# A change to a kernel

A Trainium2 kernel in raw Bass. Each change is traced through the code before it is run; then its result is given, and at the end why.

## The inputs

The reference program's inputs, by name, type and shape:

~~~text
x: float32 [8, 512, 256]
ctx_1024: float32 [8, 64, 256]
mask_BxSxS2_ff1: float32 [8, 512, 64]
L0_xattn_WQ: float32 [256, 256]
L0_xattn_bQ: float32 [256]
L0_xattn_WK: float32 [256, 256]
L0_xattn_bK: float32 [256]
L0_xattn_WV: float32 [256, 256]
L0_xattn_bV: float32 [256]
L0_xattn_Wp: float32 [256, 256]
L0_xattn_bp: float32 [256]
L0_ffn_W1: float32 [256, 1024]
L0_ffn_b1: float32 [1024]
L0_ffn_W2: float32 [1024, 256]
L0_ffn_b2: float32 [256]
L0_ffn_ln_gamma: float32 [256]
L0_ffn_ln_beta: float32 [256]
L0_ffn_Wr: float32 [256, 8]
L0_ffn_br: float32 [8]
~~~

## The kernel

This version passes the check below. Parts that the changes do not touch are left out, as marked.

~~~python
from contextlib import ExitStack
import concourse.bass as bass
from concourse import mybir
ALU = mybir.AluOpType
ACT = mybir.ActivationFunctionType
AX = mybir.AxisListType
F32 = mybir.dt.float32
F32R = mybir.dt.float32r
BF16 = mybir.dt.bfloat16
U16 = mybir.dt.uint16
U32 = mybir.dt.uint32
P = 128
EPS = 1e-5
SPARSITY = 0.1
SCALE = 0.8
BITS = (15, 16)
AHEAD = 3
class Signal:
    def __init__(self, handle, per):
        self.handle, self.per = handle, per
    def at(self, batch, count=None):
        return batch * self.per + (self.per if count is None else count)
def build_program(nc, x, ctx_in, mask, WQ, bQ, WK, bK, WV, bV, Wp, bp,
                  W1, b1, W2, b2, gamma, beta, Wr, br, out):
    B, S, D = x.shape
    CT = ctx_in.shape[1]
    F = W1.shape[1]
    E = Wr.shape[1]
    H = 16
    DK = D // H
    NT = S // P
    DC = D // P
    FC = F // P
    HH = H // 2
    R = S // H
    C = S // R
    CC = C // NT
    G = H // 2
    HG = H // 4
    KC = B * CT // P
    assert (P, DC, R * C, HH * DK, 2 * CT, HH * CT) == (128, 2, S, P, P, 512)
    def rank(n, top):
        k = max(1, int(n * SPARSITY / 2))
        return n - k + 1 if top else k
    RANKS = [rank(D * F, s % 2 == 0) for s in range(4)]
    NS = len(RANKS)
    BIAS_N = [(slice(0, FC), F), (slice(FC, FC + DC), D)]
    WN = D * F // P
    ctx = ExitStack()
    def sb(name, shape, dt=F32):
        return ctx.enter_context(nc.sbuf_tensor(name, shape, dt))
    def sig(name, per=1):
        return Signal(ctx.enter_context(nc.semaphore(name)), per)
    def sem(name):
        return ctx.enter_context(nc.semaphore(name))
    ps_s, ps_t, ps_y = (ctx.enter_context(nc.psum_tensor(f"ps_{n}", [P, 2, 512], F32)) for n in "sty")
    ps_h, ps_m = (ctx.enter_context(nc.psum_tensor(f"ps_{n}", [P, 512], F32)) for n in "hm")
    num = [ps_s[:, n, 0:DC * P].rearrange("p (c q) -> p c q", c=DC) for n in range(2)]
    raw = ps_t[:, 0, 0:NT * E]
    q_scr = nc.dram_tensor("q_scr", [B, H, 2, DK, C, R], F32, kind="Internal").ap()
    v_scr = nc.dram_tensor("v_scr", [B, CT, D], F32, kind="Internal").ap()
    k_scr = nc.dram_tensor("k_scr", [B, CT, D], F32, kind="Internal").ap()
    kh_scr = nc.dram_tensor("kh_scr", [B, 4 * DK, HG, 2, CT], F32, kind="Internal").ap()
    xt_scr = nc.dram_tensor("xt_scr", [B, P, DC * S], F32, kind="Internal").ap()
    acc_scr = nc.dram_tensor("acc_scr", [B, P, NT * (D + 1)], F32, kind="Internal").ap()
    def view(region, start, *shape):
        n = 1
        for d in shape:
            n *= d
        ap = region[:, start:start + n]
        if len(shape) == 1:
            return ap
        names = "abc"[:len(shape)]
        return ap.rearrange("p (" + " ".join(names) + ") -> p " + " ".join(names), **dict(zip(names[1:], shape[1:])))
    region_a = sb("region_a", [P, 6 * H * CT])
# ... lines 76 to 78 left out
    stage = view(region_a, 0, 4 * DC * D)
    ctxt = view(region_a, 4 * DC * D, KC, D)
    kv = view(region_a, 4 * DC * D + KC * D, 2, KC, D)
    kk = view(region_a, 4 * DC * D + 3 * KC * D, KC, D)
    sc = view(region_a, 0, 2, H * CT)
    pr = view(region_a, 2 * H * CT, 2, H * CT)
# ... lines 85 to 167 left out
    p0 = sb("p0", [P, NT])
    acc = sb("acc", [P, NT, D + 1])
    ld_w4 = [sem(f"ld_w{n}") for n in "qkvp"]
    ld_bq = sem("ld_bq")
    ld_route = sem("ld_route")
    ld_row = [sem(f"ld_row_{n}") for n in ("bk", "bv", "bp")]
    ld_ctx = sem("ld_ctx")
    ld_w = sem("ld_w12")
    ld_again = sem("ld_again")
    consts_ready = sem("consts_ready")
    eye_ready = sem("eye_ready")
    proj_hi = [sem(f"proj_hi_{n}") for n in "qkvp"]
    proj_lo = [sem(f"proj_lo_{n}") for n in "qkvp"]
    ctx_turned = sem("ctx_turned")
    ctx_hi = sem("ctx_hi")
    ctx_lo = sem("ctx_lo")
    kv_product = sem("kv_product")
    kv_biased = sem("kv_biased")
    kv_out = sem("kv_out")
    kk_in = sem("kk_in")
    k_turned = sem("k_turned")
    k_hi = sem("k_hi")
    k_lo = sem("k_lo")
    kh_out = sem("kh_out")
    bp_step = sem("bp_step")
    bp_ready = sem("bp_ready")
    w_hi = sem("w_hi")
    w_lo = sem("w_lo")
    route_w = sem("route_w")
    route_sum = sem("route_sum")
    route_ready = sem("route_ready")
    key_ready = sem("key_ready")
    state_ready = sem("state_ready")
    key_mark = sem("key_mark")
    thr_ready = sem("thr_ready")
    tier_step = sem("tier_step")
    pw_ready = sem("pw_ready")
    pw_hi = sem("pw_hi")
    pw_lo = sem("pw_lo")
    pb_ready = sem("pb_ready")
    ld_brow = sem("ld_brow")
    brow_abs = sem("brow_abs")
    bias_upto = sem("bias_upto")
    bias_order = sem("bias_order")
    bias_step = sem("bias_step")
    ind_ready = sig("ind_ready", 4)
    ind_counted = sig("ind_counted", 4)
    cnt_ready = sig("cnt_ready")
    total_ready = sig("total_ready")
    failed = sig("failed")
    lower_step = sig("lower_step")
    cand_step = sig("cand_step")
    x_in = sig("x_in", 16)
    xr_in = sig("xr_in", 16 * CC)
    keep_in = sig("keep_in", 16)
    mask_in = sig("mask_in", 16 * CC)
    v_in = sig("v_in", 32)
    k_in = sig("k_in", 16 * HH)
    q_out = sig("q_out", 2 * 16 * DC)
    q_in = sig("q_in", 2 * 16)
    ln = [dict(stats=sig(f"ln{n}_stats", NT), mean=sig(f"ln{n}_mean", NT), var=sig(f"ln{n}_var", 2),
               rstd=sig(f"ln{n}_rstd"), shift=sig(f"ln{n}_shift"), xhat=sig(f"ln{n}_xhat", NT)) for n in range(2)]
    xT_turned = sig("xT_turned")
    xT_hi = sig("xT_hi")
    xT_lo = sig("xT_lo")
    q_product = sig("q_product", DC)
    q_hi = sig("q_hi", DC)
    q_lo = sig("q_lo", DC)
    s_product = sig("s_product", NT * DC)
    s_masked = sig("s_masked", NT * DC)
    s_max = sig("s_max", NT)
    s_shifted = sig("s_shifted", NT)
    p_exp = sig("p_exp", NT)
    p_sum = sig("p_sum", NT)
    p_recip = sig("p_recip", NT)
    p_spread = sig("p_spread", NT)
    r_turned = sig("r_turned", NT)
    inv_ready = sig("inv_ready", NT)
    o_normed = sig("o_normed", NT)
    p_turned = sig("p_turned", NT)
    pT_ready = sig("pT_ready", NT)
    o_product = sig("o_product", NT)
    oT_hi = sig("oT_hi")
    oT_lo = sig("oT_lo")
    a_product = sig("a_product", 2)
    x2_ready = sig("x2_ready", 2)
    x2_turned = sig("x2_turned")
    x2T_ready = sig("x2T_ready")
    x2T_out = sig("x2T_out", 16)
    r_product = sig("r_product")
    r_var = sig("r_var", 3)
    r_rstd = sig("r_rstd")
    r_step = sig("r_step", 4)
    r_exp = sig("r_exp")
    r_sum = sig("r_sum", 3)
    r_probs = sig("r_probs", 2)
    ex = [dict(
        x2_hi=sig(f"e{e}_x2_hi"), x2_lo=sig(f"e{e}_x2_lo"),
        h_product=sig(f"e{e}_h_product", FC), gelu=sig(f"e{e}_gelu", FC),
        g_hi=sig(f"e{e}_g_hi", FC), g_lo=sig(f"e{e}_g_lo", FC),
        y_step=sig(f"e{e}_y_step", FC), y_biased=sig(f"e{e}_y_biased", DC),
        y_turned=sig(f"e{e}_y_turned"), mixed=sig(f"e{e}_mixed", NT),
        acc_io=sig(f"e{e}_acc_io", 16), out_io=sig(f"e{e}_out_io", 16 * CC)) for e in range(2)]
    xt_in = sig("xt_in", 16)
    def by_token(ap):
        return ap.rearrange("(j p) d -> p j d", p=P)
    def by_query(ap, cc):
        return ap.rearrange("(r j cc) d -> cc r j d", j=NT, cc=CC)[cc]
    def totals(k):
        return ps_m[:, (k + 1) * NS:(k + 2) * NS]
    def half(k):
        return float(2 ** (BITS[0] - 1 - k) if k < BITS[0] else 2 ** (sum(BITS) - 1 - k))
    def after(b):
        return min(b + 1, B - 1)
    def three(eng, out_ap, a, b, first=True, last=True):
        eng.matmul(out_ap, a[0], b[0], start=first, stop=False)
        eng.matmul(out_ap, a[0], b[1], start=False, stop=False)
        return eng.matmul(out_ap, a[1], b[0], start=False, stop=last)
    def hidden_in(e, b, f):
        return ps_t[:, 0, :] if (e or b == B - 1) and f % 2 else ps_h[:]
    def wait(eng, signal, batch, count=None):
        value = signal.at(batch, count)
        if value > 0:
            eng.wait_ge(signal.handle, value)
    SWITCH = (BITS[0] - AHEAD) // 4
    assert AHEAD + 4 * SWITCH == BITS[0] and 3 * (B - SWITCH) + 1 == BITS[1]
    def step_of(i, rnd):
        return (AHEAD + 4 * i) if rnd == 0 else (BITS[0] - 3 * SWITCH) + 3 * i
    def pipeline(body, between, last_expert):
        body(0, 0, first=True)
        for i in range(1, SWITCH):
            body(i, 0)
        between()
        for i in range(SWITCH, B - 1):
            body(i, 1)
        body(B - 1, 1, last=True)
        last_expert()
    block = ctx.enter_context(nc.Block())
    @block.sync
    def _(sp):
        def load_x(b):
            wait(sp, ln[0]["xhat"], b - 1)
            sp.dma_start(xa[:], by_token(x[b])).then_inc(x_in.handle, 16)
        def load_residual(b):
            wait(sp, ln[1]["xhat"], b - 1)
            wait(sp, keep_in, b - 1)
            for cc in range(CC):
                sp.dma_start(x2[cc * R:(cc + 1) * R], by_query(x[b], cc)).then_inc(xr_in.handle, 16)
        def store_queries(b):
            for n, split in enumerate((q_hi, q_lo)):
                wait(sp, split, b)
                for m in range(DC):
                    sp.dma_start(q_scr[b, :, n].rearrange("h d c r -> (d c) h r")[m * P:(m + 1) * P],
                                 qn[n][:, m, :].rearrange("p (h r) -> p h r", r=R).bitcast(F32)).then_inc(q_out.handle, 16)
        def load_queries(b):
            wait(sp, q_out, b)
            wait(sp, s_product, b - 1)
            for n in range(2):
                sp.dma_start(qs[:, 2 * n:2 * n + 2].bitcast(F32),
                             q_scr[b, 8 * n:8 * n + 8].rearrange("(g h) n d c r -> (h n d) g (c r)", h=4)).then_inc(q_in.handle, 16)
        def load_context(b):
            wait(sp, s_product, b - 1)
            for h in range(4):
                for n in range(2):
                    row = (2 * h + n) * DK
                    sp.dma_start(kbd[row:row + DK, :, :, CT * h:CT * h + CT].rearrange("p g n k -> p (g n) k").bitcast(F32),
                                 kh_scr[b, DK * h:DK * h + DK].rearrange("d g n k -> d (g n) k")).then_inc(k_in.handle, 16)
            wait(sp, s_masked, b - 1)
            for cc in range(CC):
                sp.dma_start(mk[cc * R:(cc + 1) * R], by_query(mask[b], cc)).then_inc(mask_in.handle, 16)
            wait(sp, o_product, b - 1)
            for o in range(2):
                sp.dma_start(vbd[CT * o:CT * o + CT, :, DK * o:DK * o + DK],
                             v_scr[b].rearrange("t (c d) -> (t c) d", d=DK).rearrange("(g o k) d -> o k g d", k=CT, o=2)[o]).then_inc(v_in.handle, 16)
        def load_w(n, w):
            sp.dma_start(view(region_a, n * DC * D, DC, D), w.rearrange("(c p) n -> p c n", p=P)).then_inc(ld_w4[n], 16)
        def load_row(n, v):
            sp.dma_start(rows[:, n, :], v.rearrange("(a d) -> a d", a=1).to_broadcast([P, D])).then_inc(ld_row[n], 16)
        with nc.allow_non_contiguous_dma(reason="small vectors laid out by partition"):
            sp.dma_start(ctxt[:], ctx_in.rearrange("b t d -> (b t) d").rearrange("(k p) d -> p k d", p=P)).then_inc(ld_ctx, 16)
            load_w(1, WK)
            load_row(0, bK)
            load_w(2, WV)
            load_x(0)
            load_row(1, bV)
            load_w(0, WQ)
            for m in range(DC):
                sp.dma_start(bq[:, m:m + 1], bQ.rearrange("(c d a) -> d c a", d=DK, a=1)[m * (DK // DC):(m + 1) * (DK // DC)]).then_inc(ld_bq, 16)
            sp.dma_start(wraw[:, 0].rearrange("p (c f) -> p c f", c=DC), W1.rearrange("(c p) f -> p c f", p=P)).then_inc(ld_w, 16)
            sp.dma_start(bias[:, 0, 0:FC], b1.rearrange("(c p) -> p c", p=P)).then_inc(ld_w, 16)
            sp.dma_start(bias[:, 0, FC:FC + DC], b2.rearrange("(c p) -> p c", p=P)).then_inc(ld_w, 16)
            sp.dma_start(wraw[:, 1].rearrange("p (c d) -> p c d", c=FC), W2.rearrange("(c p) d -> p c d", p=P)).then_inc(ld_w, 16)
            load_row(2, bp)
            load_w(3, Wp)
            sp.dma_start(brow[:, 0:F], b1.rearrange("(a d) -> a d", a=1).to_broadcast([P, F])).then_inc(ld_brow, 16)
            sp.dma_start(brow[:, F:F + D], b2.rearrange("(a d) -> a d", a=1).to_broadcast([P, D])).then_inc(ld_brow, 16)
            sp.dma_start(gam[:], gamma.rearrange("(c p) -> p c", p=P)).then_inc(ld_route, 16)
            sp.dma_start(bet[:], beta.rearrange("(c p) -> p c", p=P)).then_inc(ld_route, 16)
            sp.dma_start(wr[:], Wr.rearrange("(c p) e -> p c e", p=P)).then_inc(ld_route, 16)
            sp.dma_start(brb[:], br.rearrange("(a e) -> a e", a=1).to_broadcast([P, E])).then_inc(ld_route, 16)
        sp.wait_ge(kv_biased, KC)
        sp.dma_start(k_scr.rearrange("b t d -> (b t) d").rearrange("(k p) d -> p k d", p=P), kv[:, 0]).then_inc(kv_out, 16)
        load_x(1)
        sp.wait_ge(kv_out, 16)
        for b in range(B):
            sp.dma_start(kk[CT * (b % 2):CT * (b % 2) + CT, b // 2].rearrange("k (h d) -> k h d", d=DK),
                         k_scr[b].rearrange("t (c d) -> (t c) d", d=DK).rearrange("(h k) d -> k h d", k=CT)).then_inc(kk_in, 16)
        sp.wait_ge(kv_biased, 2 * KC)
        sp.dma_start(v_scr.rearrange("b t d -> (b t) d").rearrange("(k p) d -> p k d", p=P), kv[:, 1]).then_inc(kv_out, 16)
        store_queries(0)
        sp.wait_ge(k_lo, 1)
        for n in range(2):
            for c in range(DC):
                for a in range(2):
                    sp.dma_start(kh_scr[:, :, 2 * c + a, n].rearrange("b p k -> p b k"),
                                 kT[n][64 * a:64 * a + 64, c].rearrange("p (b k) -> p b k", k=CT).bitcast(F32)).then_inc(kh_out, 16)
        load_queries(0)
        sp.wait_ge(kh_out, 16 * 2 * 2 * DC)
        sp.wait_ge(kv_out, 32)
        sp.wait_ge(eye_ready, 3)
        load_context(0)
        def put_expert(b):
            wait(sp, ex[0]["mixed"], b)
            sp.dma_start(acc_scr[b], acc[:].rearrange("p t d -> p (t d)")).then_inc(ex[0]["acc_io"].handle, 16)
        def body(i, rnd, first=False, last=False):
            if i + 2 < B:
                load_x(i + 2)
            load_residual(i)
            if not last:
                store_queries(i + 1)
                load_queries(i + 1)
                load_context(i + 1)
            else:
                wait(sp, o_product, i)
                sp.dma_start(wagain[:, 0].rearrange("p (c f) -> p c f", c=DC), W1.rearrange("(c p) f -> p c f", p=P)).then_inc(ld_again, 16)
                sp.dma_start(wagain[:, 1].rearrange("p (c d) -> p c d", c=FC), W2.rearrange("(c p) d -> p c d", p=P)).then_inc(ld_again, 16)
            wait(sp, x2T_ready, i)
            sp.dma_start(xt_scr[i], x2T.rearrange("p c s -> p (c s)")).then_inc(x2T_out.handle, 16)
            wait(sp, x2_ready, i)
            wait(sp, ex[0]["mixed"], i - 1)
            sp.dma_start(keep[:], x2[:]).then_inc(keep_in.handle, 16)
            if not first:
                put_expert(i - 1)
        def last_expert():
            wait(sp, x2T_out, B - 1)
            load_batch(0)
            put_expert(B - 1)
        s = ex[1]
        def load_batch(b):
            if b == 0:
                wait(sp, ex[0]["x2_lo"], B - 1)
                wait(sp, r_product, B - 1)
            else:
                wait(sp, s["x2_lo"], b - 1)
            sp.dma_start(x2T.rearrange("p c s -> p (c s)"), xt_scr[b]).then_inc(xt_in.handle, 16)
        def load_acc(b):
            wait(sp, s["out_io"], b - 1)
            sp.dma_start(acc[:].rearrange("p t d -> p (t d)"), acc_scr[b]).then_inc(s["acc_io"].handle, 16)
        def store(b):
            wait(sp, s["mixed"], b)
            for cc in range(CC):
                sp.dma_start(by_query(out[b], cc), acc[cc * R:(cc + 1) * R, :, 0:D]).then_inc(s["out_io"].handle, 16)
        pipeline(body, lambda: None, last_expert)
        wait(sp, ex[0]["acc_io"], B - 1)
        load_acc(0)
        for b in range(1, B):
            load_batch(b)
            store(b - 1)
            load_acc(b)
        store(B - 1)
        wait(sp, ex[1]["out_io"], B - 1)
    @block.tensor
    def _(pe):
        def w_of(n, c, cols):
            return [w[:, n, c, cols] for w in wqp]
        def turn_queries_input(b):
            wait(pe, ln[0]["xhat"], b)
            wait(pe, inv_ready, b - 1)
            for c in range(DC):
                for t in range(NT):
                    mm = pe.transpose(ps_t[:, c, t * P:(t + 1) * P], xh[0][:, t, c * P:(c + 1) * P], ident[:])
            mm.then_inc(xT_turned.handle, 1)
        def queries(b, m):
            wait(pe, xT_hi, b)
            wait(pe, xT_lo, b)
            for c in range(DC):
                mm = three(pe, ps_t[:, m, :], w_of(0, c, slice(m * P, (m + 1) * P)),
                           [t[:, c, :] for t in xhT], c == 0, c == DC - 1)
            mm.then_inc(q_product.handle, 1)
        def scores(b, j):
            if j == 0:
                wait(pe, q_in, b)
                wait(pe, k_in, b)
                wait(pe, x2T_ready, b - 1)
            for g4 in range(HG):
                if j and g4 % 2 == 0:
                    wait(pe, s_masked, b, DC * (j - 1) + g4 // 2 + 1)
                dst = ps_s[:, g4 // 2, (g4 % 2) * 4 * CT:(g4 % 2 + 1) * 4 * CT]
                pe.matmul(dst, qs[:, g4, j * P:(j + 1) * P], kbd[:, g4, 0], start=True, stop=False)
                mm = pe.matmul(dst, qs[:, g4, j * P:(j + 1) * P], kbd[:, g4, 1], start=False, stop=True)
                if g4 % 2:
                    mm.then_inc(s_product.handle, 1)
        def turn_probs(b, j):
            wait(pe, p_exp, b, j + 1)
            if j == 0:
                wait(pe, r_step, b - 1, 1)
                if b == 0:
                    pe.wait_ge(route_ready, 1)
            else:
                wait(pe, pT_ready, b, j)
                if j >= 2:
                    wait(pe, inv_ready, b, j - 1)
            for n in range(G):
                mm = pe.transpose(ps_t[:, n // 4, (n % 4) * P:(n % 4 + 1) * P], pr[:, j % 2, n * P:(n + 1) * P], ident[:])
            mm.then_inc(p_turned.handle, 1)
        def turn_recips(b, j):
            wait(pe, p_spread, b, j + 1)
            wait(pe, pT_ready, b, min(j + 2, NT))
            if j == NT - 1:
                wait(pe, inv_ready, b, j)
            for c in range(DC):
                mm = pe.transpose(ps_t[:, 0, c * P:(c + 1) * P], rsx[:, j % 2, c * P:(c + 1) * P], ident[:])
            mm.then_inc(r_turned.handle, 1)
        def values(b, j):
            wait(pe, pT_ready, b, j + 1)
            if j == 0:
                wait(pe, v_in, b)
                wait(pe, s_masked, b)
            elif j >= 2:
                wait(pe, o_normed, b, j - 1)
            for n in range(G):
                quarter = 32 * (n % 4)
                mm = pe.matmul(num[j % 2][quarter:quarter + 32, n // 4, :], vbd[:, n, :],
                               pT[:, j % 2, n * P:(n + 1) * P], start=True, stop=True)
            mm.then_inc(o_product.handle, 1)
        def project(b, n):
            wait(pe, oT_hi, b)
            wait(pe, oT_lo, b)
            if b == 0:
                pe.wait_ge(bp_ready, 4)
            for t in (2 * n, 2 * n + 1):
                dst = ps_s[:, t // 2, (t % 2) * D:(t % 2) * D + D]
                pe.matmul(dst, one_row[:], bp_row[:], start=True, stop=False)
                for c in range(DC):
                    mm = three(pe, dst, [o[:, c, t * P:(t + 1) * P] for o in oT], w_of(1, c, slice(0, D)), False, c == DC - 1)
                if t % 2:
                    mm.then_inc(a_product.handle, 1)
        def turn_x2(b):
            wait(pe, ln[1]["xhat"], b)
            wait(pe, x2_ready, b)
            for c in range(DC):
                for t in range(NT):
                    mm = pe.transpose(ps_s[:, c, t * P:(t + 1) * P], xh[1][:, t, c * P:(c + 1) * P], ident[:])
            mm.then_inc(x2_turned.handle, 1)
        def router(b):
            wait(pe, x2T_ready, b)
            wait(pe, q_hi, after(b))
            wait(pe, q_lo, after(b))
            wait(pe, inv_ready, b)
            for t in range(NT):
                for c in range(DC):
                    mm = pe.matmul(raw[:, t * E:(t + 1) * E], x2T[:, c, t * P:(t + 1) * P], gw[:, c, :],
                                   start=c == 0, stop=c == DC - 1)
            mm.then_inc(r_product.handle, 1)
        def hidden(e, b, f):
            s = ex[e]
            alone = e or b == B - 1
            if f == 0:
                if e == 0 and b == 0:
                    pe.wait_ge(w_lo, 2)
                wait(pe, s["x2_hi"], b)
                wait(pe, s["x2_lo"], b)
                wait(pe, s["g_hi"], b - 1)
            elif f >= 2 or not alone:
                wait(pe, s["g_hi"], b, f - 1 if alone else f)
            for c in range(DC):
                mm = three(pe, hidden_in(e, b, f), [w[:, c * F + f * P:c * F + (f + 1) * P] for w in w1s],
                           [t[:, c, :] for t in x2s], c == 0, c == DC - 1)
            mm.then_inc(s["h_product"].handle, 1)
        def output(e, b, f):
            s = ex[e]
            if f == 0:
                wait(pe, s["y_biased"], b - 1)
                if e == 0:
                    wait(pe, s["mixed"], b - 1)
            wait(pe, s["g_lo"], b, f + 1)
            for m in range(DC):
                mm = three(pe, ps_y[:, m, :], [w[:, f * D + m * P:f * D + (m + 1) * P] for w in w2s],
                           [t[:, f % 4, :] for t in gs], f == 0, f == FC - 1)
            mm.then_inc(s["y_step"].handle, 1)
        def turn_y(e, b, dst):
            s = ex[e]
            wait(pe, s["y_biased"], b)
            if e == 1 and b == 0:
                wait(pe, ex[0]["mixed"], B - 1)
            wait(pe, s["mixed"], b - 1)
            for t in range(NT):
                for c in range(DC):
                    mm = pe.transpose(dst[:, t // 2, (t % 2) * D + c * P:(t % 2) * D + (c + 1) * P],
                                      yT[:, c, t * P:(t + 1) * P], ident[:])
            mm.then_inc(s["y_turned"].handle, 1)
        def count(k, pair):
            for s in (2 * pair, 2 * pair + 1):
                wait(pe, ind_ready, k, s + 1)
                for c in range(WN // P):
                    mm = pe.matmul(ps_m[:, s:s + 1], ind[s % 2][:, c * P:(c + 1) * P], ones_bf[:, 0:1],
                                   start=c == 0, stop=c == WN // P - 1)
                mm.then_inc(ind_counted.handle, 1)
        def total(k):
            wait(pe, cnt_ready, k)
            pe.matmul(totals(k), ones[:], cnt[:], start=True, stop=True).then_inc(total_ready.handle, 1)
        def keys_values(n, dst):
            pe.wait_ge(proj_lo[n + 1], 1)
            for k in range(KC):
                for c in range(DC):
                    mm = three(pe, dst[:, k // 2, (k % 2) * D:(k % 2) * D + D],
                               [t[:, c, k * P:(k + 1) * P] for t in cT], [w[:, n, c, :] for w in wkv],
                               c == 0, c == DC - 1)
                mm.then_inc(kv_product, 1)
        def step(k):
            count(k, 0)
            count(k, 1)
            total(k)
        pe.wait_ge(ld_ctx, 16)
        pe.wait_ge(eye_ready, 1)
        for c in range(DC):
            for k in range(KC):
                mm = pe.transpose(ps_y[:, c, k * P:(k + 1) * P], ctxt[:, k, c * P:(c + 1) * P], ident[:])
        mm.then_inc(ctx_turned, 1)
        pe.wait_ge(ctx_lo, 1)
        keys_values(0, ps_s)
        turn_queries_input(0)
        keys_values(1, ps_y)
        pe.wait_ge(proj_lo[0], 1)
        queries(0, 0)
        queries(0, 1)
        pe.wait_ge(kk_in, 16 * B)
        for c in range(DC):
            for k in range(KC):
                mm = pe.transpose(ps_s[:, c, k * P:(k + 1) * P], kk[:, k, c * P:(c + 1) * P], ident[:])
        mm.then_inc(k_turned, 1)
        pe.wait_ge(consts_ready, 5)
        for k in range(AHEAD):
            step(k)
        pe.wait_ge(route_w, 2 * DC)
        wait(pe, q_hi, 0)
        wait(pe, q_lo, 0)
        for c in range(DC):
            mm = pe.matmul(raw[:, 0:E], ones[:], bw[:, c, :], start=c == 0, stop=c == DC - 1)
        mm.then_inc(route_sum, 1)
        pe.wait_ge(proj_lo[3], 1)
        pe.wait_ge(k_lo, 1)
        scores(0, 0)
        scores(0, 1)
        scores(0, 2)
        def body(i, rnd, first=False, last=False):
            k = step_of(i, rnd)
            turn_probs(i, 0)
            scores(i, 3)
            turn_probs(i, 1)
            values(i, 0)
            turn_recips(i, 0)
            turn_probs(i, 2)
            values(i, 1)
            turn_recips(i, 1)
            values(i, 2)
            count(k, 0)
            turn_probs(i, 3)
            count(k, 1)
            turn_recips(i, 2)
            if not first:
                hidden(0, i - 1, 0)
            turn_recips(i, 3)
            total(k)
            if not last:
                turn_queries_input(i + 1)
            values(i, 3)
            count(k + 1, 0)
            if not first:
                hidden(0, i - 1, 1)
            count(k + 1, 1)
            if not last:
                queries(i + 1, 0)
            if not first:
                output(0, i - 1, 0)
                hidden(0, i - 1, 2)
            if not last:
                queries(i + 1, 1)
            project(i, 0)
            total(k + 1)
            if not first:
                hidden(0, i - 1, 3)
            project(i, 1)
            if not first:
                hidden(0, i - 1, 4)
                output(0, i - 1, 1)
            count(k + 2, 0)
            if not first:
                output(0, i - 1, 2)
            count(k + 2, 1)
            if not first:
                hidden(0, i - 1, 5)
            total(k + 2)
            turn_x2(i)
            if not first:
                output(0, i - 1, 3)
                hidden(0, i - 1, 6)
            if rnd == 0 or last:
                count(k + 3, 0)
            if not last:
                scores(i + 1, 0)
            router(i)
            if not first:
                hidden(0, i - 1, 7)
            if rnd == 0 or last:
                count(k + 3, 1)
            if not first:
                output(0, i - 1, 4)
            if rnd == 0 or last:
                total(k + 3)
            if not first:
                output(0, i - 1, 5)
            if not last:
                scores(i + 1, 1)
            if not first:
                output(0, i - 1, 6)
                output(0, i - 1, 7)
            if not last:
                scores(i + 1, 2)
            if not first:
                turn_y(0, i - 1, ps_y)
        def expert_alone(e, b, before_turn=None):
            for f in range(FC):
                hidden(e, b, f)
                if f == 1 and before_turn is not None:
                    before_turn()
                if f == 3 and e == 1 and b == 0:
                    pe.wait_ge(pw_lo, 2)
                if f >= 3:
                    output(e, b, f - 3)
            for f in range(FC - 3, FC):
                output(e, b, f)
        def last_expert():
            expert_alone(0, B - 1)
            turn_y(0, B - 1, ps_s)
        pipeline(body, lambda: None, last_expert)
        pe.wait_ge(pw_lo, 1)
        wait(pe, ex[0]["g_hi"], B - 1)
        expert_alone(1, 0)
        for b in range(1, B):
            expert_alone(1, b, lambda: turn_y(1, b - 1, ps_s))
        turn_y(1, B - 1, ps_s)
    @block.scalar
    def _(act):
        def high_queries_input(b):
            wait(act, xT_turned, b)
            wait(act, q_product, b - 1)
            act.activation(xhT[0][:], ps_t[:], ACT.Copy).then_inc(xT_hi.handle, 1)
        def high_queries(b):
            wait(act, q_out, b - 1)
            for m in range(DC):
                wait(act, q_product, b, m + 1)
                act.activation(qn[0][:, m, :], ps_t[:, m, :], ACT.Identity, bias=bq[:, m:m + 1]).then_inc(q_hi.handle, 1)
        def probs(b, j):
            wait(act, s_shifted, b, j + 1)
            wait(act, p_turned, b if j >= 2 else b - 1, j - 1 if j >= 2 else j + 3)
            wait(act, p_sum, b if j >= 2 else b - 1, j - 1 if j >= 2 else j + 3)
            act.activation(pr[:, j % 2, :], sc[:, j % 2, :], ACT.Exp).then_inc(p_exp.handle, 1)
        def turned(b, j):
            wait(act, p_turned, b, j + 1)
            wait(act, o_product, b if j >= 2 else b - 1, j - 1 if j >= 2 else j + 3)
            act.activation(pT[:, j % 2, :], ps_t[:].rearrange("p a b -> p (a b)"), ACT.Copy).then_inc(pT_ready.handle, 1)
        def keep_recips(b, j):
            wait(act, r_turned, b, j + 1)
            wait(act, o_normed, b if j >= 2 else b - 1, j - 1 if j >= 2 else j + 3)
            act.activation(inv[:, j % 2].rearrange("p c q -> p (c q)"), ps_t[:, 0, 0:DC * P], ACT.Copy).then_inc(inv_ready.handle, 1)
        def normalise(n, b, src):
            s = ln[n]
            wait(act, s["shift"], b)
            wait(act, xT_turned if n == 0 else x2_turned, b - 1)
            for t in range(NT):
                act.activation(xh[n][:, t, :], src[:, t, :], ACT.Identity, bias=shiftby[n][:, t:t + 1],
                               scale=rstd[n][:, t:t + 1]).then_inc(s["xhat"].handle, 1)
        def high_output(b):
            wait(act, o_normed, b)
            wait(act, a_product, b - 1)
            act.activation(oT[0], oTf[:], ACT.Copy).then_inc(oT_hi.handle, 1)
        def copy_x2(b):
            wait(act, x2_turned, b)
            wait(act, x2T_out, b - 1)
            wait(act, r_product, b - 1)
            wait(act, ex[0]["x2_lo"], b - 1)
            act.activation(x2T, ps_s[:], ACT.Copy).then_inc(x2T_ready.handle, 1)
        def router_exp(b):
            wait(act, r_step, b)
            act.activation(lt[:], lg[:], ACT.Exp).then_inc(r_exp.handle, 1)
        def gelu(e, b, f):
            s = ex[e]
            wait(act, s["h_product"], b, f + 1)
            wait(act, s["g_lo"], b if f >= 4 else b - 1, f - 3 if f >= 4 else f + 5)
            act.activation(g[:, f % 4, :], hidden_in(e, b, f), ACT.Gelu_apprx_tanh,
                           bias=bias[:, e, f:f + 1]).then_inc(s["gelu"].handle, 1)
            wait(act, s["y_step"], b if f >= 4 else b - 1, f - 3 if f >= 4 else f + 5)
            act.activation(gs[0][:, f % 4, :], hidden_in(e, b, f), ACT.Gelu_apprx_tanh,
                           bias=bias[:, e, f:f + 1]).then_inc(s["g_hi"].handle, 1)
        def bias_y(e, b):
            s = ex[e]
            wait(act, s["y_step"], b)
            wait(act, s["y_turned"], b - 1)
            for m in range(DC):
                act.activation(yT[:, m, :], ps_y[:, m, :], ACT.Identity,
                               bias=bias[:, e, FC + m:FC + m + 1]).then_inc(s["y_biased"].handle, 1)
        def high_x2(b):
            wait(act, x2T_ready, b)
            wait(act, ex[0]["h_product"], b - 1)
            act.activation(x2s[0][:], x2T, ACT.Copy).then_inc(ex[0]["x2_hi"].handle, 1)
        def weights_free():
            act.wait_ge(w_lo, 2)
            act.wait_ge(key_ready, 4)
        def order_bias(c):
            if c == 0:
                act.wait_ge(brow_abs, 2)
            part = slice(0, F) if c < FC else slice(F, F + D)
            row = brow[:, part]
            if c:
                act.wait_ge(bias_order, 2 * min(c, DC) + max(c - DC, 0) if c < FC else 2 * (c - FC))
            act.activation(seen[1][:, part], row, ACT.Sign, bias=sabs[:, c:c + 1], scale=-1.0,
                           accum_out=order[:, c:c + 1]).then_inc(bias_order, 1)
        act.wait_ge(ctx_turned, 1)
        act.activation(cT[0], ps_y[:], ACT.Copy).then_inc(ctx_hi, 1)
        normalise(0, 0, xa)
        high_queries_input(0)
        act.wait_ge(ld_bq, 16 * DC)
        high_queries(0)
        act.wait_ge(k_turned, 1)
        act.activation(kT[0], ps_s[:], ACT.Copy).then_inc(k_hi, 1)
        act.wait_ge(ld_w, 64)
        for n, ws in enumerate((w1s, w2s)):
            act.activation(ws[0][:], wraw[:, n, :], ACT.Copy).then_inc(w_hi, 1)
        normalise(0, 1, xa)
        probs(0, 0)
        probs(0, 1)
        def body(i, rnd, first=False, last=False):
            turned(i, 0)
            turned(i, 1)
            probs(i, 2)
            keep_recips(i, 0)
            turned(i, 2)
            probs(i, 3)
            keep_recips(i, 1)
            turned(i, 3)
            keep_recips(i, 2)
            keep_recips(i, 3)
            if not first:
                gelu(0, i - 1, 0)
            if not last:
                high_queries_input(i + 1)
            if not first:
                gelu(0, i - 1, 1)
            high_output(i)
            if not first:
                gelu(0, i - 1, 2)
            if not last:
                high_queries(i + 1)
            if not first:
                gelu(0, i - 1, 3)
            if first:
                weights_free()
            if not first:
                gelu(0, i - 1, 4)
            order_bias(i)
            normalise(1, i, x2)
            if not first:
                gelu(0, i - 1, 5)
            copy_x2(i)
            if not first:
                gelu(0, i - 1, 6)
            high_x2(i)
            if not first:
                gelu(0, i - 1, 7)
            if i < DC:
                order_bias(FC + i)
            if not last:
                probs(i + 1, 0)
            router_exp(i)
            if i + 2 < B:
                normalise(0, i + 2, xa)
            if not first:
                bias_y(0, i - 1)
            if not last:
                probs(i + 1, 1)
        def last_expert():
            for f in range(FC):
                gelu(0, B - 1, f)
            bias_y(0, B - 1)
        pipeline(body, lambda: None, last_expert)
        act.wait_ge(pb_ready, 1)
        wait(act, ex[0]["g_lo"], B - 1)
        wait(act, ex[0]["y_step"], B - 1)
        wait(act, ex[0]["y_turned"], B - 1)
        for b in range(B):
            for f in range(FC):
                gelu(1, b, f)
            bias_y(1, b)
    @block.gpsimd
    def _(pool):
        pool.memset(ident[:], 0.0).then_inc(consts_ready, 1)
        pool.wait_ge(consts_ready, 1)
        pool.affine_select(out=ident[:], in_=ident[:], compare_op=ALU.not_equal, fill=1.0, base=0,
                           pattern=[[-1, P]], channel_multiplier=1).then_inc(eye_ready, 1)
        pool.memset(ones[:], 1.0).then_inc(consts_ready, 1)
        pool.memset(ones_bf[:], 1.0).then_inc(consts_ready, 1)
        pool.memset(mhalf[:], -0.5).then_inc(consts_ready, 1)
        pool.memset(epsb[:], EPS).then_inc(consts_ready, 1)
        pool.memset(vbd[:], 0.0).then_inc(eye_ready, 1)
        pool.memset(kbd[:].rearrange("p g n k -> p (g n k)").bitcast(F32), 0.0).then_inc(eye_ready, 1)
        pool.memset(one_row[:].bitcast(F32), 0.0).then_inc(bp_step, 1)
        pool.memset(bp_row[:].bitcast(F32), 0.0).then_inc(bp_step, 1)
        pool.wait_ge(bp_step, 2)
        for n, row in enumerate((0, 32)):
            pool.memset(one_row[row:row + 1, :].bitcast(F32), 1.0).then_inc(bp_ready, 1)
            pool.wait_ge(bp_ready, n + 1)
        def rsqrt(n, b):
            s = ln[n]
            wait(pool, s["var"], b)
            pool.tensor_tensor(rstd[n][:], var[n][:], mhalf[:], ALU.pow).then_inc(s["rstd"].handle, 1)
            wait(pool, s["rstd"], b)
            pool.tensor_tensor(shiftby[n][:], nmean[n][:], rstd[n][:], ALU.mult).then_inc(s["shift"].handle, 1)
        def spread(b, j):
            wait(pool, p_recip, b, j + 1)
            wait(pool, r_turned, b if j >= 2 else b - 1, j - 1 if j >= 2 else j + 3)
            pool.tensor_copy(rsx[:, j % 2, :].rearrange("p (h d) -> p h d", d=DK),
                             rs[:, j % 2, :].unsqueeze(2).to_broadcast([P, H, DK])).then_inc(p_spread.handle, 1)
        def shift(b, j):
            wait(pool, s_max, b, j + 1)
            m = sc[:, j % 2, :].rearrange("p (h k) -> p h k", k=CT)
            pool.tensor_tensor(m, m, mx[:, j % 2, :].unsqueeze(2).to_broadcast([P, H, CT]), ALU.subtract).then_inc(s_shifted.handle, 1)
        def router_rsqrt(b):
            wait(pool, r_step, b - 1, 1)
            pool.tensor_tensor(rvar[:], rstd[1][:], rstd[1][:], ALU.mult).then_inc(r_var.handle, 1)
            wait(pool, r_var, b, 1)
            pool.tensor_tensor(rvar[:], rvar[:], mv[1][:, :, 1], ALU.mult).then_inc(r_var.handle, 1)
            wait(pool, r_var, b, 2)
            pool.tensor_tensor(rvar[:], rvar[:], epsb[:], ALU.add).then_inc(r_var.handle, 1)
            wait(pool, r_var, b)
            pool.tensor_tensor(rrstd[:], rvar[:], mhalf[:], ALU.pow).then_inc(r_rstd.handle, 1)
        def low_part(e, b, f):
            s = ex[e]
            wait(pool, s["g_hi"], b, f + 1)
            wait(pool, s["y_step"], b if f >= 4 else b - 1, f - 3 if f >= 4 else f + 5)
            pool.tensor_tensor(gs[1][:, f % 4, :], g[:, f % 4, :], gs[0][:, f % 4, :].bitcast(F32), ALU.subtract).then_inc(s["g_lo"].handle, 1)
# ... lines 919 to 953 left out
        def last_expert():
            for f in range(FC):
                low_part(0, B - 1, f)
        pipeline(body, lambda: None, last_expert)
    @block.vector
    def _(dve):
        def split(dst, src, hi_signal, hi_value, lo_signal):
            dve.tensor_copy(dst[0], src).then_inc(hi_signal, 1)
            dve.wait_ge(hi_signal, hi_value)
            dve.tensor_tensor(dst[1], src, dst[0].bitcast(F32), ALU.subtract).then_inc(lo_signal, 1)
# ... lines 964 to 976 left out
        def low_queries_input(b):
            wait(dve, xT_hi, b)
            dve.tensor_tensor(xhT[1][:], ps_t[:], xhT[0][:].bitcast(F32), ALU.subtract).then_inc(xT_lo.handle, 1)
        def low_queries(b):
            for m in range(DC):
                wait(dve, q_hi, b, m + 1)
                dve.scalar_tensor_tensor(qn[1][:, m, :], ps_t[:, m, :], bq[:, m:m + 1], qn[0][:, m, :].bitcast(F32),
                                         ALU.add, ALU.subtract).then_inc(q_lo.handle, 1)
        def low_x2(b):
            wait(dve, ex[0]["x2_hi"], b)
            dve.tensor_tensor(x2s[1][:], x2T, x2s[0][:].bitcast(F32), ALU.subtract).then_inc(ex[0]["x2_lo"].handle, 1)
        def mask_scores(b, j):
            m = sc[:, j % 2, :].rearrange("p (h k) -> p h k", k=CT)
            if j == 0:
                wait(dve, mask_in, b)
            wait(dve, p_exp, b if j >= 2 else b - 1, j - 1 if j >= 2 else j + 3)
            for n in range(DC):
                wait(dve, s_product, b, DC * j + n + 1)
                dve.tensor_tensor(m[:, n * HH:(n + 1) * HH], ps_s[:, n, :].rearrange("p (h k) -> p h k", k=CT),
                                  mk[:, j, :].unsqueeze(1).to_broadcast([P, HH, CT]), ALU.mult).then_inc(s_masked.handle, 1)
            wait(dve, s_masked, b, DC * (j + 1))
            wait(dve, s_shifted, b if j >= 2 else b - 1, j - 1 if j >= 2 else j + 3)
            dve.tensor_reduce(mx[:, j % 2, :], m, AX.X, ALU.max).then_inc(s_max.handle, 1)
        def sum_probs(b, j):
            wait(dve, p_exp, b, j + 1)
            dve.tensor_reduce(den[:, j % 2, :], pr[:, j % 2, :].rearrange("p (h k) -> p h k", k=CT), AX.X, ALU.add).then_inc(p_sum.handle, 1)
            wait(dve, p_sum, b, j + 1)
            wait(dve, p_spread, b if j >= 2 else b - 1, j - 1 if j >= 2 else j + 3)
            dve.reciprocal(rs[:, j % 2, :], den[:, j % 2, :]).then_inc(p_recip.handle, 1)
        def divide(b, j):
            wait(dve, o_product, b, j + 1)
            wait(dve, inv_ready, b, j + 1)
            if j == 0:
                wait(dve, oT_hi, b - 1)
                wait(dve, oT_lo, b - 1)
            dve.tensor_tensor(oTf[:, :, j * P:(j + 1) * P], num[j % 2], inv[:, j % 2], ALU.mult).then_inc(o_normed.handle, 1)
        def low_output(b):
            wait(dve, oT_hi, b)
            dve.tensor_tensor(oT[1], oTf[:], oT[0].bitcast(F32), ALU.subtract).then_inc(oT_lo.handle, 1)
        def add_residual(b):
            wait(dve, xr_in, b)
            for n in range(2):
                wait(dve, a_product, b, n + 1)
                half_x2 = x2[:, 2 * n:2 * n + 2, :].rearrange("p t d -> p (t d)")
                dve.tensor_tensor(half_x2, ps_s[:, n, :], half_x2, ALU.add).then_inc(x2_ready.handle, 1)
            wait(dve, x2_ready, b)
        def split_x2(b):
            wait(dve, xt_in, b)
            if b == 0:
                wait(dve, ex[0]["h_product"], B - 1)
            else:
                wait(dve, ex[1]["h_product"], b - 1)
            split([t[:] for t in x2s], x2T, ex[1]["x2_hi"].handle, ex[1]["x2_hi"].at(b), ex[1]["x2_lo"].handle)
        def over(ap):
            return ap.unsqueeze(2).to_broadcast([P, NT, E])
        def logits(b):
            wait(dve, r_product, b)
            wait(dve, r_rstd, b)
            dve.tensor_tensor(lg[:], raw.rearrange("p (t e) -> p t e", e=E), over(rrstd[:]), ALU.mult).then_inc(r_step.handle, 1)
            wait(dve, r_step, b, 1)
            dve.tensor_tensor(lg[:], lg[:], rc[:].unsqueeze(1).to_broadcast([P, NT, E]), ALU.add).then_inc(r_step.handle, 1)
            wait(dve, r_step, b, 2)
            dve.tensor_reduce(lmx[:], lg[:], AX.X, ALU.max).then_inc(r_step.handle, 1)
            wait(dve, r_step, b, 3)
            dve.tensor_tensor(lg[:], lg[:], over(lmx[:]), ALU.subtract).then_inc(r_step.handle, 1)
        def probabilities(b):
            wait(dve, r_exp, b)
            dve.tensor_reduce(s8[:], lt[:], AX.X, ALU.add).then_inc(r_sum.handle, 1)
            dve.tensor_reduce(s7[:], lt[:, :, 1:E], AX.X, ALU.add).then_inc(r_sum.handle, 1)
            wait(dve, r_sum, b, 2)
            dve.reciprocal(s8[:], s8[:]).then_inc(r_sum.handle, 1)
            wait(dve, r_sum, b)
            wait(dve, ex[0]["acc_io"], b - 1)
            dve.tensor_tensor(p0[:], lt[:, :, 0], s8[:], ALU.mult).then_inc(r_probs.handle, 1)
            dve.tensor_tensor(acc[:, :, D], s7[:], s8[:], ALU.mult).then_inc(r_probs.handle, 1)
# ... lines 1052 to 1064 left out
        def halfword(ap, upper):
            return ap.bitcast(U16).rearrange("p (n two) -> p n two", two=2)[:, :, upper]
        key_of = [[0, 0, 1, 1], [0, 2, 1, 3]]
        def compare(k, pair, rnd):
            if pair == 0:
                wait(dve, cand_step, k - 1)
            for s in (2 * pair, 2 * pair + 1):
                wait(dve, ind_counted, k if s >= 2 else k - 1, s - 1 if s >= 2 else s + 3)
                dve.tensor_scalar(ind[s % 2][:], key[:, key_of[rnd][s], :], cand[:, s:s + 1], None, ALU.is_le).then_inc(ind_ready.handle, 1)
        def counts(k):
            wait(dve, lower_step, k - 1)
            dve.tensor_scalar(lower[:], cand[:], -half(k) / 2 if half(k) > 1 else 0.0, None, ALU.add).then_inc(lower_step.handle, 1)
            wait(dve, ind_counted, k)
            wait(dve, total_ready, k - 1)
            dve.tensor_copy(cnt[:], ps_m[:, 0:NS]).then_inc(cnt_ready.handle, 1)
        def decide(k):
            wait(dve, total_ready, k)
            dve.tensor_tensor(fail[:, k, :], totals(k), ranks[:], ALU.is_lt).then_inc(failed.handle, 1)
            wait(dve, failed, k)
            wait(dve, lower_step, k)
            dst = cand if half(k) > 1 else prefix
            dve.scalar_tensor_tensor(dst[:], fail[:, k, :], half(k), lower[:], ALU.mult, ALU.add).then_inc(cand_step.handle, 1)
        def rank_bias(c):
            if c == 0:
                dve.wait_ge(brow_abs, 2)
            part = slice(0, F) if c < FC else slice(F, F + D)
            row = brow[:, part]
            if c:
                dve.wait_ge(bias_upto, 2 * min(c, DC) + max(c - DC, 0) if c < FC else 2 * (c - FC))
            dve.tensor_scalar(seen[0][:, part], row, sabs[:, c:c + 1], None, ALU.is_le, ALU.add,
                              accum_out=upto[:, c:c + 1]).then_inc(bias_upto, 1)
        def start_round(bits):
            dve.memset(cand[:], float(2 ** (bits - 1) - 1)).then_inc(state_ready, 1)
# ... lines 1098 to 1121 left out
        def lower_keys():
            for n in range(2):
                dve.tensor_copy(key[:, 2 + n, :], halfword(wraw[:, n, :], 0)).then_inc(key_ready, 1)
        def step(k, rnd):
            compare(k, 0, rnd)
            compare(k, 1, rnd)
            counts(k)
            decide(k)
# ... lines 1130 to 1142 left out
        def bias_context(n, src, row):
            dve.wait_ge(ld_row[n], 16)
            for k in range(KC):
                dve.wait_ge(kv_product, n * KC + 2 * (k // 2) + 2)
                dve.tensor_tensor(kv[:, n, k, :], src[:, k // 2, (k % 2) * D:(k % 2) * D + D], row, ALU.add).then_inc(kv_biased, 1)
        split_projection(1, [w[:, 0] for w in wkv])
        dve.wait_ge(ctx_hi, 1)
# ... lines 1150 to 1250 left out
        def perturb(dst, w, mag, tr, s, done):
            limit = thr[:].rearrange("p s two -> p (s two)").bitcast(F32)
            def done_then(ins):
                steps[0] += 1
                ins.then_inc(tier_step, 1)
                dve.wait_ge(tier_step, steps[0])
            done_then(dve.tensor_scalar(mag.bitcast(U32), w.bitcast(U32), 0x7FFFFFFF, None, ALU.bitwise_and))
            done_then(dve.tensor_scalar(tr, mag, limit[:, s:s + 1], -2.0, ALU.is_ge, ALU.mult))
            done_then(dve.scalar_tensor_tensor(tr, mag, limit[:, s + 1:s + 2], tr, ALU.is_le, ALU.add))
            done_then(dve.tensor_scalar(tr, tr, -1.0, SCALE, ALU.max, ALU.mult))
            dve.scalar_tensor_tensor(dst, tr, 1.0, w, ALU.add, ALU.mult).then_inc(done, 1)
# ... lines 1262 to 1293 left out
        def perturbed_expert(b, first=False):
            s = ex[1]
            if not first:
                split_x2(b)
            for f in range(FC):
                if f == 2 and not first:
                    mix(1, b - 1, ps_s)
                wait(dve, s["g_hi"], b, f + 1)
                wait(dve, s["y_step"], b if f >= 4 else b - 1, f - 3 if f >= 4 else f + 5)
                dve.tensor_tensor(gs[1][:, f % 4, :], g[:, f % 4, :], gs[0][:, f % 4, :].bitcast(F32), ALU.subtract).then_inc(s["g_lo"].handle, 1)
# ... lines 1304 to 1308 left out
_INS = ["x", "ctx_1024", "mask_BxSxS2_ff1", "L0_xattn_WQ", "L0_xattn_bQ", "L0_xattn_WK", "L0_xattn_bK",
        "L0_xattn_WV", "L0_xattn_bV", "L0_xattn_Wp", "L0_xattn_bp", "L0_ffn_W1", "L0_ffn_b1", "L0_ffn_W2",
        "L0_ffn_b2", "L0_ffn_ln_gamma", "L0_ffn_ln_beta", "L0_ffn_Wr", "L0_ffn_br"]
def kernel(**inputs):
# ... lines 1313 to 1317 left out
    for name in _INS:
        a = np.ascontiguousarray(inputs[name])
        arrays["in_" + name] = a
        args.append(nc.dram_tensor("in_" + name, a.shape, mybir.dt.from_np(a.dtype), kind="ExternalInput").ap())
    args.append(nc.dram_tensor("out_x", inputs["x"].shape, F32, kind="ExternalOutput").ap())
# ... lines 1323 to 1325 left out
~~~

## The check

Each version is built for the chip and then run in the instruction-level simulator with its race detector on. The run must end, and the outputs must be finite and agree with the reference within bounds. A version can fail by a data race, a semaphore race, a deadlock, NaN or inf, wrong values, a read of memory that it has not written, or a refusal by the build. The simulator fills memory that was never written with NaN and refuses most reads of bytes that still belong to an earlier tile. The race detector takes semaphore waits and drains, with what follows from them, as order. Queue order serves between TensorE's matmuls and transposes, except in the row-tile case below; on another engine it does not order a compute instruction's write after an earlier compute instruction's read, whatever the distance. It also counts as data races, when nothing orders them, two engines on one PSUM bank and 32-partition quadrant, reads included; two matmuls from different row tiles of one tiling mode into one bank and quadrant; and two Pool instructions in which different Q7 cores both read or both write the same 16 partitions, the cores being counted from each operand's start partition. A wait on an engine's compute instruction covers its earlier compute instructions. Most reads of SBUF or PSUM bytes last written under another tensor's name are refused, padding included.

## Change 1, to the kernel above

~~~diff
--- before.py
+++ after.py
@@ -325,16 +325,18 @@
             for n in range(2):
                 sp.dma_start(qs[:, 2 * n:2 * n + 2].bitcast(F32),
                              q_scr[b, 8 * n:8 * n + 8].rearrange("(g h) n d c r -> (h n d) g (c r)", h=4)).then_inc(q_in.handle, 16)
-        def load_context(b):
+        def load_keys(b):
             wait(sp, s_product, b - 1)
             for h in range(4):
                 for n in range(2):
                     row = (2 * h + n) * DK
                     sp.dma_start(kbd[row:row + DK, :, :, CT * h:CT * h + CT].rearrange("p g n k -> p (g n) k").bitcast(F32),
                                  kh_scr[b, DK * h:DK * h + DK].rearrange("d g n k -> d (g n) k")).then_inc(k_in.handle, 16)
+        def load_mask(b):
             wait(sp, s_masked, b - 1)
             for cc in range(CC):
                 sp.dma_start(mk[cc * R:(cc + 1) * R], by_query(mask[b], cc)).then_inc(mask_in.handle, 16)
+        def load_values(b):
             wait(sp, o_product, b - 1)
             for o in range(2):
                 sp.dma_start(vbd[CT * o:CT * o + CT, :, DK * o:DK * o + DK],
@@ -365,15 +367,13 @@
             sp.dma_start(bet[:], beta.rearrange("(c p) -> p c", p=P)).then_inc(ld_route, 16)
             sp.dma_start(wr[:], Wr.rearrange("(c p) e -> p c e", p=P)).then_inc(ld_route, 16)
             sp.dma_start(brb[:], br.rearrange("(a e) -> a e", a=1).to_broadcast([P, E])).then_inc(ld_route, 16)
+        load_mask(0)
         sp.wait_ge(kv_biased, KC)
         sp.dma_start(k_scr.rearrange("b t d -> (b t) d").rearrange("(k p) d -> p k d", p=P), kv[:, 0]).then_inc(kv_out, 16)
-        load_x(1)
         sp.wait_ge(kv_out, 16)
         for b in range(B):
             sp.dma_start(kk[CT * (b % 2):CT * (b % 2) + CT, b // 2].rearrange("k (h d) -> k h d", d=DK),
                          k_scr[b].rearrange("t (c d) -> (t c) d", d=DK).rearrange("(h k) d -> k h d", k=CT)).then_inc(kk_in, 16)
-        sp.wait_ge(kv_biased, 2 * KC)
-        sp.dma_start(v_scr.rearrange("b t d -> (b t) d").rearrange("(k p) d -> p k d", p=P), kv[:, 1]).then_inc(kv_out, 16)
         store_queries(0)
         sp.wait_ge(k_lo, 1)
         for n in range(2):
@@ -383,9 +383,13 @@
                                  kT[n][64 * a:64 * a + 64, c].rearrange("p (b k) -> p b k", k=CT).bitcast(F32)).then_inc(kh_out, 16)
         load_queries(0)
         sp.wait_ge(kh_out, 16 * 2 * 2 * DC)
+        sp.wait_ge(eye_ready, 3)
+        load_keys(0)
+        load_x(1)
+        sp.wait_ge(kv_biased, 2 * KC)
+        sp.dma_start(v_scr.rearrange("b t d -> (b t) d").rearrange("(k p) d -> p k d", p=P), kv[:, 1]).then_inc(kv_out, 16)
         sp.wait_ge(kv_out, 32)
-        sp.wait_ge(eye_ready, 3)
-        load_context(0)
+        load_values(0)
         def put_expert(b):
             wait(sp, ex[0]["mixed"], b)
             sp.dma_start(acc_scr[b], acc[:].rearrange("p t d -> p (t d)")).then_inc(ex[0]["acc_io"].handle, 16)
@@ -394,9 +398,11 @@
                 load_x(i + 2)
             load_residual(i)
             if not last:
+                load_keys(i + 1)
+                load_mask(i + 1)
+                load_values(i + 1)
                 store_queries(i + 1)
                 load_queries(i + 1)
-                load_context(i + 1)
             else:
                 wait(sp, o_product, i)
                 sp.dma_start(wagain[:, 0].rearrange("p (c f) -> p c f", c=DC), W1.rearrange("(c p) f -> p c f", p=P)).then_inc(ld_again, 16)
~~~

### Trace

1. The diff in order:
   - `load_context` becomes `load_keys` (kbd, k_in), `load_mask` (mk, mask_in) and `load_values` (vbd, v_in).
   - `load_mask(0)` moves ahead of the k store.
   - `load_x(1)` (xa, x_in) leaves its place after the k store.
   - The `kv_biased` 2*KC wait and the v store (kv[:,1] to v_scr, kv_out) leave theirs before `store_queries(0)`.
   - After the kh_out wait come `eye_ready` 3, `load_keys(0)`, `load_x(1)`, the v store, `kv_out` 32 and `load_values(0)`.
   - In `body`, the three loads precede `store_queries(i + 1)` and `load_queries(i + 1)`.

2. Sizes. The assert gives CT=64 and HH=8, so H=16, DK=16 and D=256. SWITCH=(15-3)/4=3 and 3*(B-3)+1=16 give B=8, so KC=4. The PSUM shapes give S=512, NT=4 and CC=4. H*CT=1024.

3. Does the new body order close a cycle on SP? Trip i=0:
   - `load_keys(1)` waits s_product 8, `load_mask(1)` waits s_masked 8, and `load_values(1)` waits o_product 4.
   - PE runs `values(0, 3)` before `queries(1, 0)`, and q_hi/q_lo of batch 1 come only after that product. The wait on o_product therefore adds nothing that depends on the queries store.
   - `values(0, *)` needs v_in 32, pT_ready, s_masked and o_normed, none of which come from a later SP line.
   - Trip i=3 has the same shape with s_product 32 and o_product 16. At i=7 the `last` branch skips the loads.

   No cycle appears here.

4. Are kbd, mk and vbd overwritten early in the body? Each helper keeps its own wait: all 8 score increments, all 8 mask increments, all 4 value increments of the previous batch. The last readers are covered. `scores(i + 1, 0)` still waits both q_in and k_in.

5. Prologue loads:
   - `load_mask(0)` waits `s_masked.at(-1)` = 0, so nothing; `mask_scores` waits mask_in 64. The allocation of mk is left out.
   - `load_keys(0)` follows kh_out 128 and eye_ready 3, so the kh_scr reads and the zeroed kbd are ordered.
   - `load_values(0)` follows kv_out 32 and the same eye_ready wait.

6. Can the later `load_x(1)` stall? It now sits behind q_hi/q_lo 0, k_lo, q_out and kh_out. ACT reaches `normalise(0, 1, xa)` only after k_hi and w_hi, so ACT closes no cycle. Where DVE takes the statistics of batch 1 relative to k_lo is in left-out lines, so that part stays open.

7. The removed order is what deserves most attention. Before, `sp.wait_ge(kv_out, 32)` stood ahead of all of `load_context(0)`, k_in included. PE `scores(0, 0)` has `wait(pe, k_in, b)`, so every score, and everything derived from one, came after the v store had finished reading kv[:,1]. Now k_in 128 can be reached before the v store is even issued. Who overwrites kv[:,1]?

8. Float offsets in region_a, 6144 long:
   - stage 0..2048
   - ctxt 2048..3072
   - kv[:,0] 3072..4096
   - kv[:,1] 4096..5120
   - kk 5120..6144
   - sc 0..2048
   - pr 2048..4096

   pr meets only ctxt and kv[:,0], and the k store is covered by `kv_out` 16. The definition of pT is left out. `pT[:, j % 2, n * P...]` with G=8 needs 2*1024 elements per partition, exactly what a region of `6 * H * CT` leaves after sc and pr. If it lies there, pT slot 0 is kv[:,1]. This is an inference from sizes, not a printed line.

9. Follow the first pT write. `turned(0, 0)` waits p_turned 1 and an o_product value of 0. p_turned comes from `turn_probs(0, 0)`, which waits p_exp 1 and route_ready. p_exp follows s_shifted, s_max, s_masked, s_product, then k_in and q_in. ACT also passed `normalise(0, 1, xa)`, which rests on x_in of batch 1.

   That DMA is issued before the v store, and its completion says nothing about the v store. The Trainium skill page "DMA: Bandwidth & Descriptors" says completion semaphores are the author's ordering between DMAs, not shared queues. The only waits on kv_out 32 are on SP, leading to `load_values(0)` and v_in. `values(0, 0)` waits v_in, but it comes after pT_ready. So ACT's write to pT[:,0] and the v store's read of kv[:,1] have no path between them.

10. Does another printed signal rescue it? route_ready, ld_brow and mask_in stem from earlier SP work. x_r, q_out of batch 1 and the body loads come after the write or do not feed `turned(0, 0)`. None carries the v store's completion.

11. Weighing. The body reorder closes through its own waits. The DVE statistics position could give a hang, but nothing printed shows it. The stronger fault is the kv_out 32 order lost from k_in: the v store reading kv[:,1] against the first pT write in the same region_a bytes. The detector would see this whatever the timing. It rests on pT filling the last third of region_a, which the sizes strongly suggest. The forecast is a data race.

Verdict before the run: it fails with a data race (chance of passing: 17 in 100).

### Result

The version failed with a data race.

~~~text
RaceCondition: Single-core race (core 0)
WRITE(region_a) without proper synchronization with prior op READ(region_a) that updates kv_out to 32, but this WRITE only waited on kv_out >= 16. The prior op is SDMA packets on HWDGE queue of SP (qSPDynamicHW) engines 0,1,2,3,4,5,6,7,8,9,10,11,12,13,14,15 (#57 on engine 0).
Prior Instruction I-119 :  SP DMACopy wait:S[kv_biased]>=8 out=[dt.float32@v_scr_set:[[256, 128], [32768, 4], [1, 256]]] in=[dt.float32@region_a_set+4096:[[6144, 128], [256, 4], [1, 256]]] queue=qSPDynamicHW mode=Copy oob_is_err=True cce_op=AluOpType.bypass single_packet=False ant_dge_precooked=True  update:S[kv_out]+=16
Current Instruction I-6543 : ACT Activation wait:S[p_turned]>=1 out=[dt.float32@region_a_set+4096:[[6144, 128], [1, 1024]]] in=[dt.float32@ps_t_set:[[1024, 128], [1, 1024]], 0, 1, 0] func=ActivationFunctionType.Copy  update:S[pT_ready]++1
~~~

## Trying a fix

Steps 8 and 9 found it: I-6543 is `turned(0, 0)` writing `pT[:, 0]` at region_a+4096, and I-119 is the v store reading `kv[:, 1]` there. ACT inherits only kv_out 16; it must itself wait for 32, leaving `load_keys(0)` early.

~~~diff
--- before.py
+++ after.py
@@ -741,4 +741,6 @@
             act.activation(pr[:, j % 2, :], sc[:, j % 2, :], ACT.Exp).then_inc(p_exp.handle, 1)
         def turned(b, j):
+            if b == 0 and j == 0:
+                act.wait_ge(kv_out, 32)
             wait(act, p_turned, b, j + 1)
             wait(act, o_product, b if j >= 2 else b - 1, j - 1 if j >= 2 else j + 3)
~~~

The k and v stores are the only printed increments of `kv_out`, so 32 means both reads of `kv` have landed. The v store waits on `kv_biased` and, through earlier SP lines, on batch 0 query and key signals; none needs `turned(0, 0)`, so no cycle appears. ACT's order covers every later pT write. Remaining risks are a second fault in the moved body loads and left-out aliases of `mk`; the printed waits make both unlikely. Chance of passing: 88 in 100.

The patched version passed the check.

The passing run confirms that count 32 closes the reported pair and shows no second fault; the patched version was not run on a chip. The wait cures the fault: `turned(0, 0)` and the ACT work behind it now come after the v store, while `load_keys(0)` keeps its early place. "ACT ... must itself wait for 32" is too strong: the wait could also stand in PE's `turn_probs(0, 0)` beside `route_ready`, since `turned(0, 0)` waits on its `p_turned`.

## Why change 1 failed

An engine's write over the source of a DMA must be ordered after that DMA's read; a wait that leads back to that DMA's full count gives that order. The Trainium skill's page "DMA: Bandwidth & Descriptors" says that only the full completion count shows that all of a DMA's data has landed. Before the change, SP's 32 wait ahead of `load_context(0)` gave that order through `k_in`, and also through `mask_in`, on which `mask_scores(0, 0)` waits. The change moves both loads ahead of that wait.

Nothing orders the two accesses on a chip either, so a late store could put probabilities into `v_scr`. Whether the timing ever allows it was not run.

The trace in hindsight. Steps 7 to 9 decided it: step 7 saw that `k_in` had lost the `kv_out` 32 order, step 8 placed `kv[:,1]`, and step 9 followed the path to `turned(0, 0)`. One detail of step 9 is false: the `o_product` value there is -1 * 4 + 3 = -1, not 0. `wait` skips either value, so the path stands. The last sentence of step 10 is too wide: SP issues the loads of `xr_in` (written `x_r` there), the stores of `q_out` for batch 1 and the other body loads after its wait for `kv_out` 32, so their signals do carry the v store's completion. None of them leads to `turned(0, 0)`, so the conclusion stands.

Step 8 inferred the left-out view of `pT` from sizes; the message settles it. Step 6 left the DVE statistics open. The patched version keeps `load_x(1)` in its new place and ends, so no hang comes from there. That pass also bears out steps 3 to 5 on the body order and the prologue loads.

To carry over. When a DMA load that gates a consumer is moved ahead of a semaphore wait, list everything later that relied on that wait through the load's own semaphore, including writes by other engines to the source bytes of an unfinished store in a shared region.
